# Two-layer graph network with attention over sparse neighbours, and a general fallback

A Trainium2 kernel in raw Bass, and a series of changes to it. Each change is traced through the code, then its result is given.

The kernel works on 4096 nodes in 32 tiles of 128 rows. The sync queue loads the node rows and the adjacency tiles; the tensor engine turns tiles, forms node products and codes the adjacency; the vector engine finds neighbours, scores them and forms softmax weights; the scalar engine does the activations and shares the copies out of PSUM with the vector engine. In the main loop the tensor, vector and scalar engines each run their own list of steps for `i` in `range(T + 6)`, with different stages of several tiles in flight at once. Order between engines comes only from semaphores: a `Signal` counts increments per tile, and `wait(eng, t)` asks for the count that tile `t` completes. PSUM banks such as `bL`, `bW`, `bO` and `bB` are shared by several stages, and a flag starts a general path when the sparse form does not apply.

## The inputs

The reference program's inputs, by name, type and shape:

~~~text
x: float32 [4096, 256]
adj: float32 [4096, 4096]
L0_gnn_weight: float32 [256, 256]
L0_gnn_bias: float32 [256]
L0_gnn_node_w: float32 [256, 1]
L0_gnn_edge_w: float32 [256, 256]
L1_gnn_W: float32 [256, 256]
~~~

## The kernel

This version passes the check below. Parts that the changes do not touch are left out, as marked.

~~~python
from contextlib import ExitStack
import concourse.bass as bass
from concourse import mybir
F32 = mybir.dt.float32
BF16 = mybir.dt.bfloat16
I32 = mybir.dt.int32
U32 = mybir.dt.uint32
ALU = mybir.AluOpType
ACT = mybir.ActivationFunctionType
AX = mybir.AxisListType
P = 128
N = 4096
D = 256
T = N // P
KC = D // P
SC = 512
NS = N // SC
NEG_BIG = -9000000000000000.0
EPS = 1e-5
BLK = 256
NBLK = N // BLK
KD = 5
TOP = 16
L = TOP + 4 + 2
LO = L - KD
K2 = 3
L2 = L - K2 + 1
LC = L2 + 1 + L + 1
# ... lines 29 to 34 left out
AHEAD = 4
assert AHEAD <= 5
DRING = 6
CRING = 18
NOWHERE = 1.0e15
F16 = mybir.dt.float16
MIDDLE = 2048
LC2 = 2 * L2 + 1
RROWS = 6
BATCH = 2
NB = T // BATCH
LB = 8
CH = KD + 1
SLOTS = 6
RING = 6
LEAD = 3
ABUF = 3
ADIAG = 3
OFTEN = 3
GRP = 8
GROUPS = [(0, 8), (8, 15), (15, 22), (22, 30), (30, 32)]
SOON = 20
FREE = GROUPS[2][1] * P
BASE = (135 + NBLK - 1) * BLK
PRE, FIRST, THREE = 6, 3, 4
EARLY, TWO = PRE + FIRST * THREE, PRE + FIRST * 2
class Signal:
    def __init__(self, sem, per=1):
        self.sem, self.per = sem, per
    def by(self, ins):
        return ins.then_inc(self.sem, 1)
    def wait(self, eng, t, k=None):
        eng.wait_ge(self.sem, t * self.per + (self.per if k is None else k))
def edge_path(nc, block, signals, flagged, flag, x, adj, w0, bias, node_w, edge_w, w1, out, table0, table1):
    adj_t = adj.rearrange("(t p) n -> t p n", p=P)
# ... lines 70 to 74 left out
    with ctx:
        def sb(name, shape, dt=F32):
            return ctx.enter_context(nc.sbuf_tensor(name, shape, dt))
        def bank(name):
            return ctx.enter_context(nc.psum_tensor(name, [P, SC], F32))
        def sem(name):
            return signals.enter_context(nc.semaphore(name))
        def sig(name, per=1):
            return Signal(sem(name), per)
        X = sb("X", [P, T, D])
        G = sb("G", [P, T, D])
        A = sb("A", [P, ABUF, N])
        AH = A[:].bitcast(BF16).rearrange("p b (n two) -> p b n two", two=2)[:, :, :, 1]
        HJ = sb("HJ", [P, SLOTS, CH, D])
        W = sb("W", [P, LB, TOP + 8])
        VAL = sb("VAL", [P, T, L])
        PEN = sb("PEN", [P, LB, L])
        DEG = sb("DEG", [P, T])
        CUM = sb("CUM", [P, LB, LO])
        HALF = sb("HALF", [P, T])
        NEGC = sb("NEGC", [P, T])
        NBR = sb("NBR", [P, T, CH], U32)
        ROW = sb("ROW", [P, T])
        SQ = sb("SQ", [P, T, 2])
        NATT = sb("NATT", [P, T])
        MV = sb("MV", [P, T, 2])
        VE = sb("VE", [P, GRP, 2])
# ... lines 102 to 104 left out
        RSTD = sb("RSTD", [P, T])
        NEGM = sb("NEGM", [P, T])
        DINV = sb("DINV", [P, T])
        MZ = sb("MZ", [P, KC, D])
        NW = sb("NW", [P, D])
        NL = sb("NL", [P, T])
        HT = sb("HT", [P, 2, KC, P])
        W0 = sb("W0", [P, KC, D])
        W1 = sb("W1", [P, KC, D])
        BIAS = sb("BIAS", [P, D])
# ... lines 115 to 126 left out
        POW = sb("POW", [P, NBLK, P], BF16)
        C2 = sb("C2", [P, 2, BLK])
        PT = sb("PT", [P, BATCH, TOP + 2], U32)
        RES = sb("RES", [P, BATCH, TOP])
        EI = sb("EI", [P, BATCH, L], U32)
        WI = sb("WI", [P, BATCH, L], I32)
        WN = sb("WN", [P, BATCH, L], I32)
        DV = sb("DV", [P, BATCH, KD])
        PLC = sb("PLC", [P, BATCH, LO])
        LST = sb("LST", [P, T, LC])
        DIST = sb("DIST", [P, 2, P])
        R = sb("R", [P, RING, P])
        RT = sb("RT", [P, RING, P])
        MAT = sb("MAT", [P, RING, LO])
# ... lines 141 to 144 left out
        SD = sb("SD", [P, RING, KD])
        SO = sb("SO", [P, 2])
        SM = sb("SM", [P, 2, LO])
        SR = sb("SR", [P, 2, L + 1])
        MS = sb("MS", [P, 2])
        EX = sb("EX", [P, 2, L + 1])
# ... lines 151 to 153 left out
        WE = sb("WE", [P, 2])
        DG = sb("DG", [P, 2, CH, P])
        ZT = sb("ZT", [P, 2, KC, P])
        st = sb("st", [P, 2, 6])
        junk = sb("junk", [P, N // 2], BF16)
        JF = junk[:].bitcast(F32)
        EW = JF[:, 0:KC * D].rearrange("p (c n) -> p c n", c=KC)
        EWT = JF[:, KC * D:].rearrange("p (c n) -> p c n", c=KC)
        zs = sb("zs", [P, 8])
        badm, badn = DIST[:, 0, 0:T], DIST[:, 1, 0:T]
        bC = [bank("code0"), bank("code1")]
        bL, bG, bB, bW, bZ, bO = (bank(n) for n in ("lists", "g_rows", "by_row", "at_edges", "z", "o"))
        PL = bL[:, 0:LO + 1 + L]
        WT, BR = bW[:, 0:LO], bW[:, 64:64 + LO]
        PFX = bL[:, 256:256 + BATCH]
        FROW = bL[0:1, 384:384 + P]
        ZROW, ZALL, ZSUM = bW[0:1, 384:384 + P], bW[:, 264:265], bO[:, 272:273]
        TP, PP = [b[:, 0:D] for b in (bZ, bO, bB)], [bB[:, D:2 * D], bG[:, 0:D]]
        bT, bP, bY = (bZ, bW), (bO, bB), (bG, bL)
        YD, YS, Y2 = prod, C2, JF.rearrange("p (b d) -> p b d", b=4)[:, 0:2, :]
        OT = JF.rearrange("p (b d) -> p b d", b=4)[:, 2:4, :]
        AF = A[:].rearrange("p b n -> p (b n)")
        fresh = [0]
        def af(n):
            fresh[0] += n
            assert fresh[0] <= ABUF * N
            return AF[:, fresh[0] - n:fresh[0]]
        MK = af(T * L2).rearrange("p (t k) -> p t k", t=T)
        CUM2 = af(T * L2).rearrange("p (t k) -> p t k", t=T)
# ... lines 183 to 195 left out
        EA = af(SOON * D).rearrange("p (s d) -> p s d", s=SOON)
        YA = af(2 * D).rearrange("p (b d) -> p b d", b=2)
        HJF = HJ[:].rearrange("p s c d -> p (s c) d")
# ... lines 199 to 209 left out
        ve0, sq0, rstd0, negm0 = (sig(n) for n in ("var0", "root0", "rstd0", "negmean0"))
        h0, xb, turned0, ht0, g_ps, g_sb, logit = (sig(n) for n in ("h0", "x_plus_bias", "h0_turned", "h0T_kept", "g_product", "g_kept", "node_logit"))
        stored0 = [sem(f"table0_stored{i}") for i in range(T // GRP)]
        node = sem("node_softmax_steps")
        code, top8, cleared, found, checked = sig("coded"), sig("top8"), sig("top8_cleared"), sig("found"), sig("squares_summed", 2)
        dec = Signal(sem("decoded"), 12 + BATCH)
        count, nbrd, half = sig("counted"), sig("nbr_direct"), sig("half")
        prefix, place = sig("prefix"), Signal(sem("placed"), 3)
        dist, rmat, listed = sig("distance"), sig("rows_matrix"), sig("listed")
        match, jr, nbr, row, rtm = (sig(n) for n in ("match", "nbr_summed", "nbr", "edge_row", "edge_matrix"))
        gath = [sem(f"gathered{i}") for i in range(SLOTS)]
        gexp, score, scm, srow = sig("g_at_edges"), sig("scores", CH), sig("score_placed"), sig("scores_by_row")
# ... lines 222 to 237 left out
        end_d, end_p = sem("flag_dve"), sem("flag_turned")
        ysum, yd, turned1, y_ps, y_sb, o1_ps, o1_sb, o_add = (sig(n) for n in ("direct_summed", "y_summed", "y_turned", "y_product", "y_kept", "o1_product", "o1_kept", "o1_added"))
        stored = [sem(f"out_stored{i}") for i in range(2)]
        NGRP = T // GRP
        def late(i):
            if i < THREE:
                return range(PRE + FIRST * i, PRE + FIRST * (i + 1))
            t = EARLY + (i - THREE) // 2
            return range(t, min(t + 1, T)) if i % 2 == 0 else range(0)
        def product_in(t):
            return PP[t % 2] if t < TWO else PP[0]
        def turned_in(t):
            return TP[t % 2] if t < EARLY else TP[2]
        @block.sync
        def _(sp):
            sp.dma_start(EW, edge_w.rearrange("(c p) n -> p c n", p=P)).then_inc(in_e, 16)
            for i in range(NGRP):
                g = slice(i * GRP, (i + 1) * GRP)
                sp.dma_start(X[:, g, :], x_t[:, g, :]).then_inc(in_x[i], 16)
                if i == 0:
                    sp.dma_start(NW[:], node_w.rearrange("n o -> o n").broadcast_to([P, D])).then_inc(in_n, 16)
                    sp.dma_start(BIAS[:], bias.rearrange("(o n) -> o n", o=1).broadcast_to([P, D])).then_inc(in_n, 16)
            def load(t):
                if t >= ABUF:
                    code.wait(sp, t - ABUF)
                    checked.wait(sp, t - ABUF)
                sp.dma_start(A[:, t % ABUF, :], adj_t[t]).then_inc(in_a[t % ABUF], 16)
# ... lines 265 to 328 left out
        def _(v):
            V = nc.vector
# ... lines 331 to 341 left out
            v.wait_ge(edge_prod, 1)
            V.tensor_copy(JF[:, KC * D:], bZ[:]).then_inc(edge_prod, 1)
            def v_stat(t):
                if t % GRP == 0:
                    v.wait_ge(in_x[t // GRP], 16)
                stat0.by(V.bn_stats(st[:, t % 2, :], X[:, t, :]))
                stat0.wait(v, t)
                aggr0.by(V.bn_aggr(MV[:, t, :], st[:, t % 2, :]))
            def roots0(i):
                gs = slice(i * GRP, (i + 1) * GRP)
                sq0.wait(v, i)
                rstd0.by(V.reciprocal(RSTD[:, gs], SQ0[:, i, :]))
                rstd0.wait(v, i)
                negm0.by(V.scalar_tensor_tensor(NEGM[:, gs], MV[:, gs, 0], -1.0, RSTD[:, gs], ALU.mult, ALU.mult))
            def keep_ht(t):
                turned0.wait(v, t)
                if t >= 2:
                    g_ps.wait(v, t - 2)
                ht0.by(V.tensor_copy(HT[:, t % 2].rearrange("p c n -> p (c n)"), turned_in(t)))
            def top(t):
                code.wait(v, t)
                if t % BATCH == 0 and t >= LB:
                    dec.wait(v, t // BATCH - LB // BATCH)
                top8.by(V.max(W[:, t % LB, 0:8], bC[t % 2][:, 0:BLK]))
            def clear(t):
                top8.wait(v, t)
                cleared.by(V.match_replace(C2[:, t % 2, :], W[:, t % LB, 0:8], bC[t % 2][:, 0:BLK], 0.0))
            def rest(t):
                cleared.wait(v, t)
                found.by(V.max(W[:, t % LB, 8:16], C2[:, t % 2, :]))
            def decode(b):
# ... lines 373 to 375 left out
                WB = W[:, ls, :]
                WU = WB.bitcast(U32)
# ... lines 378 to 411 left out
            def positions(b):
                ts = slice(b * BATCH, (b + 1) * BATCH)
                ls = slice(b * BATCH % LB, b * BATCH % LB + BATCH)
                prefix.wait(v, b)
                place.by(V.tensor_tensor(PLC[:], CUM[:, ls, :], PFX.unsqueeze(2).broadcast_to([P, BATCH, LO]), ALU.add))
                half.wait(v, b)
                place.by(V.scalar_tensor_tensor(NEGC[:, ts], PFX, -1.0, HALF[:, ts], ALU.mult, ALU.subtract))
                place.wait(v, b, 1)
                place.by(V.tensor_tensor(LST[:, ts, L2 - LO:L2], PLC[:], VAL[:, ts, KD:L], ALU.mult))
            def rows_matrix(t):
                dist.wait(v, t)
                if t >= RING:
                    wt_ps.wait(v, t - RING)
                rmat.by(V.tensor_scalar(R[:, t % RING, :], DIST[:, t % 2, :], HALF[:, t:t + 1], None, ALU.is_le))
            def matches(t):
                listed.wait(v, t)
                match.by(V.tensor_scalar(MAT[:, t % RING, :], PL[:, 0:LO], par1[:], None, ALU.is_equal))
                row.by(V.tensor_scalar(ROW[:, t:t + 1], PL[:, LO:LO + 1], -float(t * P), None, ALU.add))
            def neighbours(t):
                match.wait(v, t)
                jr.by(V.tensor_tensor_reduce(out=tl[:], in0=PL[:, LO + 1 + KD:], in1=MAT[:, t % RING, :], scale=1.0, scalar=0.0,
                                             op0=ALU.mult, op1=ALU.add, accum_out=js[:]))
            def last_neighbour(t):
                jr.wait(v, t)
                nbr.by(V.tensor_scalar(NBR[:, t, KD:CH], js[:], float(BASE), float(N), ALU.add, ALU.min))
            def edge_matrix(t, signal):
                row.wait(v, t)
                signal.by(V.tensor_scalar(RT[:, t % RING, :], col1[:], ROW[:, t:t + 1], None, ALU.is_equal))
            def direct_score(t, k):
                n = CH * t + k
                if k == 0:
                    v.wait_ge(gath[t % SLOTS], 16 * CH * (t // SLOTS + 1))
                    g_sb.wait(v, t)
                if n < 2:
                    logit.wait(v, T - 1)
                if n >= 2:
                    v.wait_ge(score.sem, n - 1)
                score.by(V.tensor_tensor_reduce(out=prod[:, n % 2], in0=G[:, t, 0:D], in1=HJ[:, t % SLOTS, k, :], scale=1.0, scalar=0.0,
                                                op0=ALU.mult, op1=ALU.add, accum_out=SD[:, t % RING, k:k + 1]))
            def edge_score(t):
                n = CH * t + KD
                gexp.wait(v, t)
                v.wait_ge(score.sem, n - 1)
                score.by(V.tensor_tensor_reduce(out=prod[:, n % 2], in0=bG[:, 0:D], in1=HJ[:, t % SLOTS, KD, :], scale=1.0, scalar=0.0,
                                                op0=ALU.mult, op1=ALU.add, accum_out=SO[:, t % 2:t % 2 + 1]))
            def place_score(t):
                score.wait(v, t)
                scm.by(V.tensor_scalar(SM[:, t % 2, :], MAT[:, t % RING, :], SO[:, t % 2:t % 2 + 1], None, ALU.mult))
            def mask(t):
                if t >= 2:
                    expd.wait(v, t - 2)
                smask.by(V.tensor_tensor(SR[:, t % 2, 0:KD], PEN[:, t % LB, 0:KD], SD[:, t % RING, :], ALU.subtract))
                srow.wait(v, t)
                smask.by(V.tensor_tensor(SR[:, t % 2, KD:L], PEN[:, t % LB, KD:L], BR, ALU.subtract))
            def row_max(t):
                smask.wait(v, t)
                smax.by(V.tensor_reduce(MS[:, t % 2:t % 2 + 1], SR[:, t % 2, :], AX.X, ALU.min))
            def diagonal(t, k):
                if k == ADIAG:
                    expd.wait(v, t)
                    if t >= 2:
                        zt_ps.wait(v, t - 2)
                diag.by(V.tensor_scalar(DG[:, t % 2, k, :], ident[:], EX[:, t % 2, k:k + 1], None, ALU.mult))
            def edge_weight(t):
                wt_ps.wait(v, t)
                wedge.by(V.tensor_tensor_reduce(out=tl[:], in0=WT, in1=MAT[:, t % RING, :], scale=1.0, scalar=0.0,
                                                op0=ALU.mult, op1=ALU.add, accum_out=WE[:, t % 2:t % 2 + 1]))
            def weighted_matrix(t):
                wedge.wait(v, t)
                diag.by(V.tensor_scalar(DG[:, t % 2, KD, :], RT[:, t % RING, :], WE[:, t % 2:t % 2 + 1], None, ALU.mult))
            def inverse(t):
                expd.wait(v, t)
                inv.by(V.reciprocal(rs[:, t % 4:t % 4 + 1], es[:, t % 4:t % 4 + 1]))
            def row_scale(t):
                inv.wait(v, t)
                if t == 0:
                    v.wait_ge(node, 9)
                rscale.by(V.tensor_tensor(rsn[:, t % 2:t % 2 + 1], rs[:, t % 4:t % 4 + 1], NATT[:, t:t + 1], ALU.mult))
            def attended(t):
                o_ps.wait(v, t)
                rscale.wait(v, t)
                if t % 4 == 0:
                    xb.wait(v, t // 4)
                x1.by(V.scalar_tensor_tensor(X[:, t, :], bO[:, 0:D], rsn[:, t % 2:t % 2 + 1], X[:, t, :], ALU.mult, ALU.add))
            def stats1(t):
                x1.wait(v, t)
                stat1.by(V.bn_stats(st[:, t % 2, :], X[:, t, :]))
            def means1(t):
                stat1.wait(v, t)
                aggr1.by(V.bn_aggr(MV[:, t, :], st[:, t % 2, :]))
            def norm_a(i):
                a, b = GROUPS[i]
                aggr1.wait(v, b - 1)
                V.tensor_scalar_add(VE[:, 0:b - a, 0], MV[:, a:b, 1], EPS)
                ve1.by(V.tensor_scalar_add(VE[:, 0:b - a, 1], DEG[:, a:b], 1.0))
# ... lines 507 to 515 left out
            def variance0(i):
                aggr0.wait(v, (i + 1) * GRP - 1)
                ve0.by(V.tensor_scalar_add(VE0[:, i, :], MV[:, i * GRP:(i + 1) * GRP, 1], EPS))
            for i in range(NGRP):
# ... lines 520 to 524 left out
                if i == 0:
                    v.wait_ge(edge_prod, 3)
                    V.tensor_copy(MZ[:].rearrange("p c n -> p (c n)"), bO[:]).then_inc(edge_prod, 1)
                    for k in range(NBLK):
                        ins = V.tensor_scalar(POW[:, k, :], ident[:], float(BLK << k), None, ALU.mult)
# ... lines 530 to 541 left out
            def lists(t):
                matches(t)
                neighbours(t)
                last_neighbour(t)
                edge_matrix(t, rtm)
# ... lines 547 to 568 left out
            def add_bias(i):
                ts = slice(4 * i, 4 * i + 4)
                v.wait_ge(in_n, 32)
                h0.wait(v, 4 * i + 3)
                xb.by(V.tensor_tensor(X[:, ts, :], X[:, ts, :], BIAS[:].unsqueeze(1).broadcast_to([P, 4, D]), ALU.add))
            def node_step(i):
                if i == 0:
                    logit.wait(v, T - 1)
                    V.reduce_max(zs[:, 0:1], NL[:], AX.X).then_inc(node, 1)
                if i == 1:
                    v.wait_ge(node, 2)
                    V.reduce_max(zs[0:1, 1:2], ZROW, AX.X).then_inc(node, 1)
                if i == 2:
                    v.wait_ge(node, 4)
                    V.tensor_scalar_mul(zs[:, 2:3], ZALL, -1.0).then_inc(node, 1)
                if i == 4:
                    v.wait_ge(node, 7)
                    V.reciprocal(zs[:, 5:6], ZSUM).then_inc(node, 1)
                    v.wait_ge(node, 8)
                    V.tensor_scalar_mul(NATT[:], NATT[:], zs[:, 5:6]).then_inc(node, 1)
            def stream():
                step = lambda k: p_dve.wait(v, 0, k)
# ... lines 591 to 624 left out
            def rows2(t):
                n = (HIGH2[t] - LOW2[t] + 1) * P
                dist2.wait(v, t)
                if t >= 2:
                    listed2.wait(v, t - 2)
                rmat2.by(V.tensor_scalar(R2[:, t % 2, 0:n], DIST2[:, t % 2, 0:n], HALF2[:, t:t + 1], None, ALU.is_le))
# ... lines 631 to 646 left out
            def edges2(t):
                n = HIGH2[t] - LOW2[t] + 1
                row2.wait(v, t)
                if t >= 2:
                    y_ps.wait(v, t - 2)
                rt2.by(V.tensor_tensor(RT2S[:, t % 2, 0:n * P].rearrange("p (c n) -> p c n", c=n), col1[:].unsqueeze(1).broadcast_to([P, n, P]),
                                       ROW2[:, t % RROWS, 0:n].unsqueeze(2).broadcast_to([P, n, P]), ALU.is_equal))
# ... lines 654 to 668 left out
            def flag_all():
                v.wait_ge(end_p, 1)
                V.reduce_max(zs[0:1, 7:8], FROW, AX.X).then_inc(end_d, 1)
                v.wait_ge(end_d, 8)
                V.tensor_copy(flag[0:1, :], zs[0:1, 7:8]).then_inc(flagged, 1)
            for i in range(T + 6):
# ... lines 675 to 685 left out
                    neighbours(i)
                if 0 <= i - T - 2 < AHEAD:
                    lists2(i - T - 2)
                if w:
                    direct_score(i - 2, 0)
                if u:
                    last_neighbour(i)
                if z:
                    row_scale(i - 5)
                for t in late(i)[0:2]:
                    keep_ht(t)
                if w:
                    direct_score(i - 2, 1)
                if w:
                    direct_score(i - 2, 2)
                if u:
                    edge_matrix(i, rtm)
                if w:
                    direct_score(i - 2, 3)
                if f:
                    top(i + LEAD)
                if w:
                    direct_score(i - 2, 4)
                if f:
                    clear(i + LEAD)
                if w:
                    edge_score(i - 2)
                if i > 1 and i % BATCH == BATCH - 1 and i + 1 < T:
                    positions((i + 1) // BATCH)
                if i == 2:
                    node_step(i)
                if w:
                    place_score(i - 2)
                for k in range(ADIAG, KD):
                    if c:
                        diagonal(i - 3, k)
                for t in late(i)[2:3]:
                    keep_ht(t)
                if f:
                    rest(i + LEAD)
                if z:
                    attended(i - 5)
                if c:
                    inverse(i - 3)
                    edge_weight(i - 3)
                if z:
                    stats1(i - 5)
                if c:
                    weighted_matrix(i - 3)
                if 1 < i < T - 1:
                    rows_matrix(i + 1)
                if z:
                    means1(i - 5)
                for n, (_, b) in enumerate(GROUPS):
                    if b == i - 4:
                        norm_a(n)
                if i != 2:
                    node_step(i)
                if i < T // 4:
                    add_bias(i)
                if 0 <= i - T - 1 < AHEAD:
                    rows2(i - T - 1)
                for n, (_, b) in enumerate(GROUPS):
                    if b == i - (5 if b < T else 4):
                        norm_b(n)
                if f and (i + LEAD) % BATCH == BATCH - 1:
                    decode((i + LEAD) // BATCH)
# ... lines 753 to 792 left out
        def _(a):
            S_ = nc.scalar
            def squares(t, j):
                if j == 0:
                    a.wait_ge(in_a[t % ABUF], 16 * (t // ABUF + 1))
                if 2 * t + j >= 1:
                    a.wait_ge(checked.sem, 2 * t + j)
                checked.by(S_.activation(junk[:], A[:, t % ABUF, j * (N // 2):(j + 1) * (N // 2)], ACT.Square, accum_out=SQ[:, t, j:j + 1]))
            def g_keep(t):
                g_ps.wait(a, t)
                a.wait_ge(stored0[t // GRP], 16)
                logit.wait(a, t)
                g_sb.by(S_.copy(G[:, t, :], product_in(t)))
            def distance(t):
                place.wait(a, t // BATCH, 2)
                if t >= 2:
                    rmat.wait(a, t - 2)
                dist.by(S_.activation(DIST[:, t % 2, :], epos[:, 0:P], ACT.Abs, bias=NEGC[:, t:t + 1]))
            def distance2(t):
                n = (HIGH2[t] - LOW2[t] + 1) * P
                if t == 0:
                    negc2.wait(a, 0)
                if t >= 2:
                    rmat2.wait(a, t - 2)
                dist2.by(S_.activation(DIST2[:, t % 2, 0:n], epos[:, 0:n], ACT.Abs, bias=NEGC2[:, t:t + 1]))
            def exponent(t):
                smax.wait(a, t)
                if t >= 2:
                    inv.wait(a, t - 2)
                    diag.wait(a, t - 2)
                    diag_a.wait(a, t - 2)
                    wt_ps.wait(a, t - 2)
                expd.by(S_.activation(EX[:, t % 2, :], SR[:, t % 2, :], ACT.Exp, bias=MS[:, t % 2:t % 2 + 1], scale=-1.0, accum_out=es[:, t % 4:t % 4 + 1]))
            def diagonal(t, k):
                if k == 0:
                    expd.wait(a, t)
                    if t >= 2:
                        zt_ps.wait(a, t - 2)
                diag_a.by(S_.activation(DG[:, t % 2, k, :], ident[:], ACT.Relu, scale=EX[:, t % 2, k:k + 1]))
            def keep_z(t):
                zt_ps.wait(a, t)
                if t >= 2:
                    o_ps.wait(a, t - 2)
                zt_sb.by(S_.copy(ZT[:, t % 2].rearrange("p c n -> p (c n)"), bZ[:, 0:D]))
            def next_h(t):
                for n, (b, _) in enumerate(GROUPS):
                    if b == t:
                        nm1.wait(a, n)
                h1.by(S_.activation(G[:, t, 0:D], X[:, t, :], ACT.Relu, bias=NEGM[:, t:t + 1], scale=RSTD[:, t:t + 1]))
                for b, e in GROUPS:
                    if t == e - 1:
                        h1.wait(a, t)
                        a.dma_start(t1_t[:, b:e, :], G[:, b:e, 0:D]).then_inc(stored1[e > GROUPS[2][1]], 16)
            a.wait_ge(c_dve, 1)
            S_.copy(HJ[:].rearrange("p s c d -> p (s c) d"), prod[:, 0:1, :].broadcast_to([P, SLOTS * CH, D])).then_inc(c_hj, 1)
            for i in range(NGRP):
                ve0.wait(a, i)
                sq0.by(S_.activation(SQ0[:, i, :], VE0[:, i, :], ACT.Sqrt))
                negm0.wait(a, i)
                for t in range(i * GRP, (i + 1) * GRP):
                    h0.by(S_.activation(G[:, t, 0:D], X[:, t, :], ACT.Relu, bias=NEGM[:, t:t + 1], scale=RSTD[:, t:t + 1]))
            squared = 0
            def squares_next(k):
                nonlocal squared
                for _ in range(min(k, 2 * T - squared)):
                    squares(squared // 2, squared % 2)
                    squared += 1
# ... lines 860 to 862 left out
            squares_next(1)
            for t in range(PRE):
                g_keep(t)
                if t % 2 == 0:
                    squares_next(1)
            def node_exp(i):
                if i == 3:
                    a.wait_ge(node, 5)
                    S_.activation(NATT[:], NL[:], ACT.Exp, bias=zs[:, 2:3], accum_out=zs[:, 3:4]).then_inc(node, 1)
            made = 0
            ready = 0
            for i in range(T + 6):
                if 1 <= i < 3:
                    distance(i + 1)
                if 0 <= i - 3 < T:
                    exponent(i - 3)
                    for k in range(ADIAG):
                        diagonal(i - 3, k)
                squares_next(1)
                if i < THREE:
                    g_keep(late(i)[0])
                squares_next(1)
                if 3 <= i < T - 1:
                    distance(i + 1)
                for t in late(i)[1 if i < THREE else 0:]:
                    g_keep(t)
                node_exp(i)
                if 0 <= i - 4 < T:
                    keep_z(i - 4)
                for _ in range(3 if i + LEAD >= T else 1):
                    if made < ready:
                        next_h(made)
                        made += 1
                for n, (b, e) in enumerate(GROUPS):
                    if e == i - 4:
# ... lines 898 to 900 left out
                        ve1.wait(a, n)
                        sq1.by(S_.activation(RT2[:, 0:e - b], VE[:, 0:e - b], ACT.Sqrt))
                    if e == i - 5:
                        ready = e
# ... lines 905 to 909 left out
            for t in range(T + 1):
                if t + AHEAD + 2 < T:
                    distance2(t + AHEAD + 2)
                if t < T:
                    turned1.wait(a, t)
                    if t >= 2:
                        o1_ps.wait(a, t - 2)
                    y_sb.by(S_.copy(ZT[:, t % 2].rearrange("p c n -> p (c n)"), bT[t % 2][:, 0:D]))
                if t >= 1:
                    n = t - 1
                    o1_ps.wait(a, n)
                    if n >= 2:
                        o_add.wait(a, n - 2)
                    o1_sb.by(S_.activation(Y2[:, n % 2, :], bP[n % 2][:, 0:D], ACT.Relu, scale=DINV[:, n:n + 1]))
        @block.tensor
        def _(pe):
            MM = nc.tensor.matmul
            pe.wait_ge(c_dve, 7)
            pe.wait_ge(in_e, 16)
            for k in range(KC):
                for d in range(KC):
                    mm = nc.tensor.transpose(bZ[:, d * D + k * P:d * D + (k + 1) * P], EW[:, k, d * P:(d + 1) * P], ident[:])
            mm.then_inc(edge_prod, 1)
            pe.wait_ge(edge_prod, 2)
            for k in range(KC):
                for d in range(KC):
                    mm = MM(bO[:, k * D:(k + 1) * D], EWT[:, d, k * P:(k + 1) * P], EWT[:, d, :], start=d == 0, stop=d == KC - 1)
            mm.then_inc(edge_prod, 1)
            pe.wait_ge(edge_prod, 4)
            pe.wait_ge(in_n, 32)
            pe.wait_ge(c_pow, 1)
            def turn0(t):
                h0.wait(pe, t)
                if t >= 2:
                    ht0.wait(pe, t - 2)
                if t >= EARLY:
                    g_sb.wait(pe, t - 1)
                for c in range(KC):
                    mm = nc.tensor.transpose(turned_in(t)[:, c * P:(c + 1) * P], G[:, t, c * P:(c + 1) * P], ident[:])
                turned0.by(mm)
            def product0(t):
                ht0.wait(pe, t)
                if t >= 2:
                    g_sb.wait(pe, t - 2 if t < TWO else t - 1)
                for c in range(KC):
                    mm = MM(product_in(t), HT[:, t % 2, c, :], MZ[:, c, :], start=c == 0, stop=c == KC - 1)
                g_ps.by(mm)
            def codes(t):
                pe.wait_ge(in_a[t % ABUF], 16 * (t // ABUF + 1))
                if t >= 2:
                    cleared.wait(pe, t - 2)
                MM(bC[t % 2][:, 0:BLK], ones_row[:], iota_row[:], start=True, stop=False)
                for k in range(NBLK):
                    mm = MM(bC[t % 2][:, 0:BLK], POW[:, k, :], AH[:, t % ABUF, (NBLK - 1 - k) * BLK:(NBLK - k) * BLK], start=False, stop=k == NBLK - 1)
                code.by(mm)
            def prefixes(b):
                count.wait(pe, b)
                if b >= 1:
                    row.wait(pe, b * BATCH - 1)
                    jr.wait(pe, b * BATCH - 1)
                prefix.by(MM(PFX, below[:], CUM[:, b * BATCH % LB:b * BATCH % LB + BATCH, LO - 1], start=True, stop=True))
            def to_edges2(t):
                rmat2.wait(pe, t)
# ... lines 973 to 977 left out
                for k in range(HIGH2[t] - LOW2[t] + 1):
                    mm = MM(PL2[t % 2][:, k, :], R2[:, t % 2, k * P:(k + 1) * P], L16[:, t, :], start=True, stop=True)
                listed2.by(mm)
            def to_edges(t):
                rmat.wait(pe, t)
                place.wait(pe, t // BATCH)
                if t >= 1:
                    row.wait(pe, t - 1)
                    jr.wait(pe, t - 1)
                listed.by(MM(PL, R[:, t % RING, :], LST[:, t, L2 - LO:L2 + 1 + L], start=True, stop=True))
            def g_edges(t):
                g_sb.wait(pe, t if t else TWO - 1)
                if t >= 1:
                    score.wait(pe, t - 1)
                gexp.by(MM(bG[:, 0:D], R[:, t % RING, :], G[:, t, 0:D], start=True, stop=True))
            def by_row(t):
                scm.wait(pe, t)
                rtm.wait(pe, t)
                if t >= 1:
                    smask.wait(pe, t - 1)
                    wedge.wait(pe, t - 1)
                else:
                    pe.wait_ge(node, 5)
                srow.by(MM(BR, RT[:, t % RING, :], SM[:, t % 2, :], start=True, stop=True))
            def to_weights(t):
                expd.wait(pe, t)
                if t >= 1:
                    wedge.wait(pe, t - 1)
                wt_ps.by(MM(WT, R[:, t % RING, :], EX[:, t % 2, KD:L], start=True, stop=True))
            def weighted(t):
                diag.wait(pe, t)
                diag_a.wait(pe, t)
                if t >= 1:
                    zt_sb.wait(pe, t - 1)
                for d in range(KC):
                    for c in range(CH):
                        mm = MM(bZ[:, d * P:(d + 1) * P], HJ[:, t % SLOTS, c, d * P:(d + 1) * P], DG[:, t % 2, c, :], start=c == 0, stop=c == CH - 1)
                zt_ps.by(mm)
            def attended(t):
                zt_sb.wait(pe, t)
                if t >= 1:
                    x1.wait(pe, t - 1)
                else:
                    pe.wait_ge(node, 8)
                for d in range(KC):
                    mm = MM(bO[:, 0:D], ZT[:, t % 2, d, :], W0[:, d, :], start=d == 0, stop=d == KC - 1)
                o_ps.by(mm)
            for n in range(LEAD):
                codes(n)
            turn0(0)
            turn0(1)
            prefixes(0)
            to_edges(0)
            to_edges(1)
            for t in range(PRE):
                product0(t)
                if t + 2 < PRE:
                    turn0(t + 2)
            for i in range(T + 6):
                if i == 1:
                    prefixes(1)
                if 2 <= i < T:
                    to_edges(i)
                if i == 5:
                    pe.wait_ge(in_w, 32)
                for t in late(i)[0:2]:
                    turn0(t)
                if i + LEAD < T:
                    codes(i + LEAD)
                if i == T:
                    p_dve.wait(pe, 0, 12)
                    MM(TOT2, ones[:], CUM2[:, :, L2 - 1], start=True, stop=True)
                    MM(PFX2, below[:], CUM2[:, :, L2 - 1], start=True, stop=True).then_inc(p_ps, 1)
                if 0 <= i - 2 < T:
                    g_edges(i - 2)
                if 0 <= i - 3 < T and i < T:
                    to_weights(i - 3)
                if i > 1 and i % BATCH == BATCH - 1 and i + 1 < T:
                    prefixes((i + 1) // BATCH)
                if i == 1:
                    pe.wait_ge(node, 1)
                    MM(ZROW, zs[:, 0:1], ident[:], start=True, stop=True).then_inc(node, 1)
                if i == 2:
                    pe.wait_ge(node, 3)
                    MM(ZALL, ones[0:1, :], zs[0:1, 1:2], start=True, stop=True).then_inc(node, 1)
                if i == 4:
                    pe.wait_ge(node, 6)
                    MM(ZSUM, ones[:], zs[:, 3:4], start=True, stop=True).then_inc(node, 1)
                if 0 <= i - 5 < T:
                    attended(i - 5)
                for t in late(i):
                    product0(t)
                    if t + 2 in late(i):
                        turn0(t + 2)
                if 0 <= i - 4 < T:
                    weighted(i - 4)
                if 0 <= i - 3 < T and i >= T:
                    to_weights(i - 3)
                if 0 <= i - 2 < T:
                    by_row(i - 2)
                if 0 <= i - T - 1 < AHEAD:
                    to_edges2(i - T - 1)
                if i == T + 3:
                    pe.wait_ge(end_d, 7)
                    MM(FROW, zs[:, 6:7], ident[:], start=True, stop=True).then_inc(end_p, 1)
            def gathered_sum(t):
                if t >= 2:
                    yd.wait(pe, t - 2)
                rt2.wait(pe, t)
                for c in range(LOW2[t], HIGH2[t] + 1):
                    pe.wait_ge(gc[c % CRING], 16 * (c // CRING + 1))
                    k = c - LOW2[t]
                    mm = MM(bY[t % 2][:, 0:D], RT2S[:, t % 2, k * P:(k + 1) * P], HJF[:, DRING * (K2 - 1) + c % CRING, :], start=c == LOW2[t], stop=c == HIGH2[t])
                y_ps.by(mm)
            def turn1(t):
# ... lines 1093 to 1115 left out
    def __init__(self, sem, per=0, base=0):
        self.sem, self.per, self.base, self.n = sem, per, base, 0
    def done(self, ins):
        self.n += 1
        ins.then_inc(self.sem, 1)
    def at(self, turn, k):
        return turn * self.per + (self.base + k)
    def link(self, eng, turn, ins):
        self.done(ins)
        eng.wait_ge(self.sem, self.at(turn, self.n))
def general_path(nc, block, flagged, flag, x, adj, w0, bias, node_w, edge_w, w1, out, table):
# ... lines 1127 to 1129 left out
    with ExitStack() as ctx:
        def sb(name, shape, dt=F32):
            return ctx.enter_context(nc.sbuf_tensor("general_" + name, shape, dt))
        def ps(name):
            return ctx.enter_context(nc.psum_tensor("general_" + name, [P, SC], F32))
        def sem(name):
            return ctx.enter_context(nc.semaphore(name))
        X = sb("X", [P, T, D])
        QT = sb("QT", [P, KC, N])
        SUP = sb("SUP", [P, T, D])
        AT = sb("AT", [P, N])
        S = sb("S", [P, N])
        PT = sb("PT", [P, 2, SC])
        W0 = sb("W0", [P, KC, D])
        EW = sb("EW", [P, KC, D])
        W1 = sb("W1", [P, KC, D])
        NW = sb("NW", [P, KC])
        BIAS = sb("BIAS", [P, D])
# ... lines 1148 to 1153 left out
        Z = sb("Z", [P, T])
        NATT = sb("NATT", [P, T])
        DI = sb("DI", [P, T])
# ... lines 1157 to 1302 left out
        def _(a):
            a.wait_ge(flagged, 1)
            wanted = a.value_load(flag[0:1, 0:1])
            with a.If(wanted > 0):
                a.sem_inc(g_begin, 1)
                a.wait_ge(g_begin, 5)
                with a.Fori(0, T) as t:
                    a.wait_ge(dsem[0], t * D1 + 6)
                    nc.scalar.activation(c1(4), c1(3), ACT.Sqrt).then_inc(asem[0], 1)
                    a.wait_ge(psem[0], t * P1 + 1)
                    nc.scalar.copy(hT[:].rearrange("p c n -> p (c n)"), psT[0][:, 0:D]).then_inc(asem[0], 1)
                    a.wait_ge(psem[0], t * P1 + 2)
                    nc.scalar.copy(QT[:, :, bass.ds(t * P, P)], psQ[:, 0:D].rearrange("p (c n) -> p c n", c=KC)).then_inc(asem[0], 1)
                a.wait_ge(dsem[1], 2)
                nc.scalar.activation(NATT[:], Z[:], ACT.Exp, bias=c1(8), accum_out=c1(9)).then_inc(asem[1], 1)
                with a.Fori(0, T) as t:
                    a.wait_ge(dsem[2], t * D2 + D2 + 28)
                    nc.scalar.activation(S[:], S[:], ACT.Exp, bias=c1(8), accum_out=c1(9)).then_inc(asem[2], 1)
                    for g in range(NS):
                        a.wait_ge(psem[2], t * P2 + 8 + g + 1)
                        nc.scalar.copy(PT[:, g % 2, :], psT[g % 2][:]).then_inc(asem[2], 1)
                    a.wait_ge(dsem[2], t * D2 + D2 + 39)
                    nc.scalar.activation(c1(4), c1(3), ACT.Sqrt).then_inc(asem[2], 1)
                    a.wait_ge(dsem[2], t * D2 + D2 + 42)
                    nc.scalar.activation(c1(14), c1(13), ACT.Sqrt).then_inc(asem[2], 1)
                with a.Fori(0, T) as t:
                    for g in range(NS):
                        a.wait_ge(psem[3], t * P3 + P3 + g + 1 + (g > 0) * (g - 1))
                        nc.scalar.copy(PT[:, g % 2, :], psT[g % 2][:]).then_inc(asem[3], 1)
                    a.wait_ge(psem[3], t * P3 + P3 + 17)
                    nc.scalar.copy(hT[:].rearrange("p c n -> p (c n)"), psT[0][:, 0:D]).then_inc(asem[3], 1)
            a.nop()
        @block.tensor
# ... lines 1336 to 1343 left out
                def turn(src):
                    for c in range(KC):
                        mm = nc.tensor.transpose(psT[0][:, c * P:(c + 1) * P], src[:, c * P:(c + 1) * P], ident[:])
                    return mm
# ... lines 1348 to 1360 left out
                def transposes(src, g):
                    for k in range(SC // P):
                        b = g * (SC // P) + k
                        mm = nc.tensor.transpose(psT[g % 2][:, k * P:(k + 1) * P], src[:, b * P:(b + 1) * P], ident[:])
                    return mm
                def products(g):
                    for k in range(SC // P):
                        b = g * (SC // P) + k
                        mm = nc.tensor.matmul(psO[:, 0:D], PT[:, g % 2, k * P:(k + 1) * P], SUP[:, b, :], start=b == 0, stop=b == T - 1)
                    return mm
# ... lines 1371 to 1409 left out
def build(nc, x, adj, w0, bias, node_w, edge_w, w1, out):
    with ExitStack() as ctx:
        flag = ctx.enter_context(nc.sbuf_tensor("flag", [P, 1], I32))
        table0 = nc.dram_tensor("h0_rows", [N + 1, D], F32, kind="Internal").ap()
        table1 = nc.dram_tensor("h1_rows", [N + 1, D], F32, kind="Internal").ap()
        signals = ctx.enter_context(ExitStack())
        flagged = ctx.enter_context(nc.semaphore("flagged"))
# ... lines 1417 to 1419 left out
_INS = ["x", "adj", "L0_gnn_weight", "L0_gnn_bias", "L0_gnn_node_w", "L0_gnn_edge_w", "L1_gnn_W"]
def kernel(**inputs):
# ... lines 1422 to 1427 left out
    for name in _INS:
        a = _np.ascontiguousarray(inputs[name])
        arrays[f"in_{name}_dram"] = a
        args.append(nc.dram_tensor(f"in_{name}_dram", a.shape, _mybir.dt.from_np(a.dtype), kind="ExternalInput").ap())
    args.append(nc.dram_tensor("out_0_dram", (N, D), _mybir.dt.float32, kind="ExternalOutput").ap())
# ... lines 1433 to 1436 left out
~~~

## The check

Each version is built for the chip and then run in the instruction-level simulator with its race detector on. The run must end, and the outputs must be finite and agree with the reference within bounds. A version can fail by a data race (a PSUM bank conflict among them), a semaphore race, a deadlock, NaN or inf, wrong values, a read of memory that it has not written, or a refusal by the build. The simulator fills memory that was never written with NaN and refuses most reads of bytes that still belong to an earlier tile.

## Change 1, to the kernel above

~~~diff
--- before.py
+++ after.py
@@ -996,8 +996,6 @@
                 if t >= 1:
                     smask.wait(pe, t - 1)
                     wedge.wait(pe, t - 1)
-                else:
-                    pe.wait_ge(node, 5)
                 srow.by(MM(BR, RT[:, t % RING, :], SM[:, t % 2, :], start=True, stop=True))
             def to_weights(t):
                 expd.wait(pe, t)
@@ -1017,8 +1015,6 @@
                 zt_sb.wait(pe, t)
                 if t >= 1:
                     x1.wait(pe, t - 1)
-                else:
-                    pe.wait_ge(node, 8)
                 for d in range(KC):
                     mm = MM(bO[:, 0:D], ZT[:, t % 2, d, :], W0[:, d, :], start=d == 0, stop=d == KC - 1)
                 o_ps.by(mm)
~~~

The change removes two first-tile waits on the tensor engine: `node` at 5 in `by_row(0)` and `node` at 8 in `attended(0)`. Two things are to be checked: whether `node_step(2)` has read `ZALL` before `by_row(0)` writes `BR` in the same bank `bW`, and whether `node_step(4)` has read `ZSUM` before `attended(0)` writes `bO`.

In the vector engine's turn `i == 2`, `node_step(i)` stands ahead of `place_score(i - 2)`. It reads `ZALL` in `bW`; `place_score(0)` then raises `scm` to 1. `by_row(0)` keeps `scm.wait(pe, t)`, which asks for 1, before writing `BR`. The Trainium skill's PSUM page calls the vector queue a strict FIFO, so this count stands behind the `ZALL` read.

`node_step(4)`, near the end of the vector engine's turn 4, reads `ZSUM` and then itself waits for `node` at 8, so every later vector instruction follows that read. `attended(0)` is issued in the tensor engine's turn 5, after `to_weights(2)`, whose `expd.wait(pe, t)` needs `exponent(2)`, hence `row_max(2)` and `mask(2)`. `mask(2)` waits for `srow` of tile 2, which `by_row(2)` gives only after `place_score(2)` in the vector engine's turn 4. No line from there to `node_step(4)` calls `mask`, so `mask(2)` runs behind the `ZSUM` read, and `bO` is written later still. Removing waits closes no circle.

Verdict: it passes the check.

Result: the version passed the check.

## Change 2, to the kernel above

~~~diff
--- before.py
+++ after.py
@@ -57,7 +57,7 @@
 FREE = GROUPS[2][1] * P
 BASE = (135 + NBLK - 1) * BLK
 PRE, FIRST, THREE = 6, 3, 4
-EARLY, TWO = PRE + FIRST * THREE, PRE + FIRST * 2
+EARLY = PRE + FIRST * THREE
 class Signal:
     def __init__(self, sem, per=1):
         self.sem, self.per = sem, per
@@ -168,7 +168,7 @@
         PFX = bL[:, 256:256 + BATCH]
         FROW = bL[0:1, 384:384 + P]
         ZROW, ZALL, ZSUM = bW[0:1, 384:384 + P], bW[:, 264:265], bO[:, 272:273]
-        TP, PP = [b[:, 0:D] for b in (bZ, bO, bB)], [bB[:, D:2 * D], bG[:, 0:D]]
+        TP, PP = [b[:, 0:D] for b in (bZ, bO, bB)], bB[:, D:2 * D]
         bT, bP, bY = (bZ, bW), (bO, bB), (bG, bL)
         YD, YS, Y2 = prod, C2, JF.rearrange("p (b d) -> p b d", b=4)[:, 0:2, :]
         OT = JF.rearrange("p (b d) -> p b d", b=4)[:, 2:4, :]
@@ -244,8 +244,6 @@
                 return range(PRE + FIRST * i, PRE + FIRST * (i + 1))
             t = EARLY + (i - THREE) // 2
             return range(t, min(t + 1, T)) if i % 2 == 0 else range(0)
-        def product_in(t):
-            return PP[t % 2] if t < TWO else PP[0]
         def turned_in(t):
             return TP[t % 2] if t < EARLY else TP[2]
         @block.sync
@@ -692,7 +690,7 @@
                     last_neighbour(i)
                 if z:
                     row_scale(i - 5)
-                for t in late(i)[0:2]:
+                for t in late(i)[0:2 if i else 3]:
                     keep_ht(t)
                 if w:
                     direct_score(i - 2, 1)
@@ -719,7 +717,7 @@
                 for k in range(ADIAG, KD):
                     if c:
                         diagonal(i - 3, k)
-                for t in late(i)[2:3]:
+                for t in late(i)[2:3] if i else ():
                     keep_ht(t)
                 if f:
                     rest(i + LEAD)
@@ -736,6 +734,8 @@
                     rows_matrix(i + 1)
                 if z:
                     means1(i - 5)
+                for t in late(i)[4:]:
+                    keep_ht(t)
                 for n, (_, b) in enumerate(GROUPS):
                     if b == i - 4:
                         norm_a(n)
@@ -802,7 +802,7 @@
                 g_ps.wait(a, t)
                 a.wait_ge(stored0[t // GRP], 16)
                 logit.wait(a, t)
-                g_sb.by(S_.copy(G[:, t, :], product_in(t)))
+                g_sb.by(S_.copy(G[:, t, :], PP))
             def distance(t):
                 place.wait(a, t // BATCH, 2)
                 if t >= 2:
@@ -878,14 +878,18 @@
                     exponent(i - 3)
                     for k in range(ADIAG):
                         diagonal(i - 3, k)
+                if i == 0:
+                    for t in late(i):
+                        g_keep(t)
                 squares_next(1)
-                if i < THREE:
+                if 1 <= i < THREE:
                     g_keep(late(i)[0])
                 squares_next(1)
                 if 3 <= i < T - 1:
                     distance(i + 1)
-                for t in late(i)[1 if i < THREE else 0:]:
-                    g_keep(t)
+                if i > 0:
+                    for t in late(i)[1 if i < THREE else 0:]:
+                        g_keep(t)
                 node_exp(i)
                 if 0 <= i - 4 < T:
                     keep_z(i - 4)
@@ -949,10 +953,10 @@
                 turned0.by(mm)
             def product0(t):
                 ht0.wait(pe, t)
-                if t >= 2:
-                    g_sb.wait(pe, t - 2 if t < TWO else t - 1)
+                if t >= 1:
+                    g_sb.wait(pe, t - 1)
                 for c in range(KC):
-                    mm = MM(product_in(t), HT[:, t % 2, c, :], MZ[:, c, :], start=c == 0, stop=c == KC - 1)
+                    mm = MM(PP, HT[:, t % 2, c, :], MZ[:, c, :], start=c == 0, stop=c == KC - 1)
                 g_ps.by(mm)
             def codes(t):
                 pe.wait_ge(in_a[t % ABUF], 16 * (t // ABUF + 1))
@@ -986,7 +990,7 @@
                     jr.wait(pe, t - 1)
                 listed.by(MM(PL, R[:, t % RING, :], LST[:, t, L2 - LO:L2 + 1 + L], start=True, stop=True))
             def g_edges(t):
-                g_sb.wait(pe, t if t else TWO - 1)
+                g_sb.wait(pe, t)
                 if t >= 1:
                     score.wait(pe, t - 1)
                 gexp.by(MM(bG[:, 0:D], R[:, t % RING, :], G[:, t, 0:D], start=True, stop=True))
@@ -1034,13 +1038,17 @@
                 if t + 2 < PRE:
                     turn0(t + 2)
             for i in range(T + 6):
+                if i == 0:
+                    for t in late(i):
+                        turn0(t)
+                        product0(t)
                 if i == 1:
                     prefixes(1)
                 if 2 <= i < T:
                     to_edges(i)
                 if i == 5:
                     pe.wait_ge(in_w, 32)
-                for t in late(i)[0:2]:
+                for t in late(i)[0:2] if i > 0 else ():
                     turn0(t)
                 if i + LEAD < T:
                     codes(i + LEAD)
@@ -1065,7 +1073,7 @@
                     MM(ZSUM, ones[:], zs[:, 3:4], start=True, stop=True).then_inc(node, 1)
                 if 0 <= i - 5 < T:
                     attended(i - 5)
-                for t in late(i):
+                for t in late(i) if i > 0 else ():
                     product0(t)
                     if t + 2 in late(i):
                         turn0(t + 2)
~~~

The change keeps every node product in one half of `bB`, dropping `bG` and `TWO`, and moves the turns, products and copies of `late(0)` earlier. Two things are to be checked: whether each `product0(t)` writes `PP` only after `g_keep(t - 1)` has read it, and whether the new orders at `i == 0` on the three engines let every `ht0`, `turned0` and `g_sb` wait be met.

`product0(t)` now has `g_sb.wait(pe, t - 1)` for every `t >= 1`, a count of `t`. `g_keep` runs in tile order, first `range(PRE)` and then each `late(i)`, and raises `g_sb` once per copy of `PP`. A count of `t` therefore means that tiles 0 to `t - 1` have left `PP`. Turned tiles below 18 lie in `bZ` and `bO`; from 18 on, in the other half of `bB`, `turn0` waits for `g_sb` of `t - 1`, and `product0` for `ht0` of `t`. `bG` holds no product now, so `g_edges(0)` needs only tile 0 of `G`.

At `i == 0` the tensor engine issues `turn0` and `product0` for tiles 6, 7 and 8, then `codes(3)`. The vector engine issues `keep_ht(6)`, `keep_ht(7)` and `keep_ht(8)` ahead of `top(3)`, which waits for `code`. These need `turned0` of the same tile and `g_ps` of tiles 4, 5 and 6, all issued earlier. The scalar engine's `g_keep(6)` to `g_keep(8)` precede that turn's `squares_next(1)`. Each tile's wait is met by the step before it.

Verdict: it passes the check.

Result: the version passed the check.

## Change 3, on top of change 2

~~~diff
--- before.py
+++ after.py
@@ -717,7 +717,7 @@
                 for k in range(ADIAG, KD):
                     if c:
                         diagonal(i - 3, k)
-                for t in late(i)[2:3] if i else ():
+                for t in late(i)[2:3]:
                     keep_ht(t)
                 if f:
                     rest(i + LEAD)
@@ -730,12 +730,12 @@
                     stats1(i - 5)
                 if c:
                     weighted_matrix(i - 3)
+                for t in late(i)[3:4]:
+                    keep_ht(t)
                 if 1 < i < T - 1:
                     rows_matrix(i + 1)
                 if z:
                     means1(i - 5)
-                for t in late(i)[4:]:
-                    keep_ht(t)
                 for n, (_, b) in enumerate(GROUPS):
                     if b == i - 4:
                         norm_a(n)
~~~

The change drops the `if i else ()` condition from the `late(i)[2:3]` loop and replaces the `late(i)[4:]` loop with an earlier one over `late(i)[3:4]`. Two things are to be checked: whether `keep_ht` runs exactly once for each tile of every `late(i)`, and whether the `ht0` count that `product0(t)` awaits stands for the copy of tile `t` into `HT`.

`late(0)` is `range(6, 9)`. At `i == 0` the slice `late(i)[0:2 if i else 3]` already calls `keep_ht` for tiles 6, 7 and 8; `late(i)[2:3]` now calls it for tile 8 again. For other `i` the two slices give each tile once. `late(i)[3:4]` is always empty, since no `late(i)` holds more than three tiles.

Each call raises `ht0` by one. Tiles 0 to 5 give 6, and turn 0 gives 4, so the count is 10 with nine tiles copied. `product0(9)` in the tensor engine's turn 1 waits for exactly 10, before `keep_ht(9)` has run. Waits ahead of `turn0(9)` cannot stand for that copy, because `keep_ht(9)` itself waits for `turned0` of tile 9. Those after it are `ht0` of tile 8, `cleared` of tile 2 and `node` at 1, which the vector engine has given by the end of turn 0, `h0` of tile 10 and `g_sb` of tile 8 from the scalar engine, and the load of adjacency tile 4.

So the matmul may read `HT[:, 1]` while `keep_ht(9)` has yet to write it or is writing it, and nothing orders the two: a data race on `HT`.

Verdict: it fails with a data race.

Result: the version failed with a data race.

~~~text
RaceCondition: Single-core race (core 0)
READ(HT) without proper synchronization with prior op WRITE(HT) which is DVE instruction #279, but this READ is only synchronized with DVE instructions through #271.
Prior Instruction I-1868 : DVE TensorCopy wait:S[g_product]>=8 out=[dt.float32@HT_set+256:[[512, 128], [1, 256]]] in=[dt.float32@o_set:[[512, 128], [1, 256]]]  update:S[h0T_kept]++1
Current Instruction I-6789 :  PE Matmult wait:S[g_kept]>=9 out=[dt.float32@by_row_set+256:[[512, 128], [1, 256]]] in=[dt.float32@MZ_set:[[512, 128], [1, 256]], dt.float32@HT_set+256:[[512, 128], [1, 128]]] start_tensor_calc=True stop_tensor_calc=False tile_size=(128, 128) tile_position=(0, 0) 
~~~

## Change 4, on top of change 2

~~~diff
--- before.py
+++ after.py
@@ -734,8 +734,6 @@
                     rows_matrix(i + 1)
                 if z:
                     means1(i - 5)
-                for t in late(i)[4:]:
-                    keep_ht(t)
                 for n, (_, b) in enumerate(GROUPS):
                     if b == i - 4:
                         norm_a(n)
@@ -1021,8 +1019,6 @@
                 zt_sb.wait(pe, t)
                 if t >= 1:
                     x1.wait(pe, t - 1)
-                else:
-                    pe.wait_ge(node, 8)
                 for d in range(KC):
                     mm = MM(bO[:, 0:D], ZT[:, t % 2, d, :], W0[:, d, :], start=d == 0, stop=d == KC - 1)
                 o_ps.by(mm)
@@ -1062,6 +1058,9 @@
                     to_weights(i - 3)
                 if i > 1 and i % BATCH == BATCH - 1 and i + 1 < T:
                     prefixes((i + 1) // BATCH)
+                if i in (1, 2, 4):
+                    row.wait(pe, i)
+                    jr.wait(pe, i)
                 if i == 1:
                     pe.wait_ge(node, 1)
                     MM(ZROW, zs[:, 0:1], ident[:], start=True, stop=True).then_inc(node, 1)
~~~

The change removes the `late(i)[4:]` loop and the `node` wait in `attended(0)`, and adds `row` and `jr` waits before the three node matmuls. Two things are to be checked: whether `node_step(4)` has read `ZSUM` before `attended(0)` writes `bO`, and whether the vector engine can reach `row` and `jr` of tile `i` without a result the tensor engine issues after those waits.

`attended(0)` is issued in the tensor engine's turn 5, after `to_weights(2)`. That step's `expd.wait(pe, t)` stands for `exponent(2)`, which needs `row_max(2)` and so `mask(2)`. `mask(2)` needs `by_row(2)`, hence `place_score(2)` in the vector engine's turn 4, and no line between there and `node_step(4)` calls it. `node_step(4)` waits for its own `node` count of 8 after reading `ZSUM`, so `mask(2)` follows the read and `bO` is written after both.

At `i == 1`, `prefixes(1)` has already waited for `row` and `jr` of tile 1. At 2 and 4, `matches(i)` needs `listed` from `to_edges(i)`, issued at the head of the same tensor turn, and `neighbours(i)` needs only `match`. `neighbours(i)` stands ahead of that vector turn's `direct_score`, `top` and `place_score`. The turns before it need `code` of tiles 4 and 6, turned tiles 11 and 17, `ZROW` and `wt_ps` of tile 0, all from earlier tensor turns; `mask(1)` needs `by_row(1)`, from turn 3. Both counts arrive. The removed loop ran over an empty slice.

Verdict: it passes the check.

Result: the version passed the check.

## Change 5, on top of change 4

~~~diff
--- before.py
+++ after.py
@@ -167,7 +167,7 @@
         WT, BR = bW[:, 0:LO], bW[:, 64:64 + LO]
         PFX = bL[:, 256:256 + BATCH]
         FROW = bL[0:1, 384:384 + P]
-        ZROW, ZALL, ZSUM = bW[0:1, 384:384 + P], bW[:, 264:265], bO[:, 272:273]
+        ZROW, ZALL, ZSUM = FROW, bL[:, 264:265], bL[:, 272:273]
         TP, PP = [b[:, 0:D] for b in (bZ, bO, bB)], bB[:, D:2 * D]
         bT, bP, bY = (bZ, bW), (bO, bB), (bG, bL)
         YD, YS, Y2 = prod, C2, JF.rearrange("p (b d) -> p b d", b=4)[:, 0:2, :]
@@ -710,8 +710,6 @@
                     edge_score(i - 2)
                 if i > 1 and i % BATCH == BATCH - 1 and i + 1 < T:
                     positions((i + 1) // BATCH)
-                if i == 2:
-                    node_step(i)
                 if w:
                     place_score(i - 2)
                 for k in range(ADIAG, KD):
@@ -737,8 +735,7 @@
                 for n, (_, b) in enumerate(GROUPS):
                     if b == i - 4:
                         norm_a(n)
-                if i != 2:
-                    node_step(i)
+                node_step(i)
                 if i < T // 4:
                     add_bias(i)
                 if 0 <= i - T - 1 < AHEAD:
@@ -998,8 +995,6 @@
                 if t >= 1:
                     smask.wait(pe, t - 1)
                     wedge.wait(pe, t - 1)
-                else:
-                    pe.wait_ge(node, 5)
                 srow.by(MM(BR, RT[:, t % RING, :], SM[:, t % 2, :], start=True, stop=True))
             def to_weights(t):
                 expd.wait(pe, t)
~~~

The change moves `ZROW`, `ZALL` and `ZSUM` into `bL`, puts `node_step(2)` at the later common place, and drops the `node` wait in `by_row(0)`. Two things are to be checked: whether `node_step` reads from `bL` are kept apart from the next `to_edges` or `prefixes` write to that bank, and whether `by_row(0)` needs no `node` ordering for `bW`.

`node_step(2)` now stands behind `rows_matrix(3)` in the vector engine's turn 2 and reads `ZALL` in `bL`. `to_edges(3)` writes that bank next, waiting for `rmat` of tile 3, `place` of batch 1, and `row` and `jr` of tile 2, all issued ahead of the read: a fault, but in tensor turn 3. `by_row(0)` writes `bW`, which holds no node value now, so it needs no `node` wait.

Turn 1 breaks sooner. `prefixes(1)` writes `PFX` in `bL`, and `positions(1)` reads it twice, for `PLC` and `NEGC`. The tensor engine then writes `ZROW`, in the same bank. Its waits on the vector engine in between are `ht0` of tiles 7 and 8, `cleared` of tile 2, `row` and `jr` of tile 1, which `prefixes(1)` had already awaited, and `node` at 1. `positions(1)` needs `prefixes(1)`, issued after `product0(8)` and so after `keep_ht(8)`; no line from there to `decode(1)` calls it, so it follows `node_step(0)`.

No wait covers its reads. Partition 0 lies in their first quadrant, and the Trainium skill's PSUM page counts any such overlap as a collision.

Verdict: it fails with a data race.

Result: the version failed with a data race.

~~~text
PsumBankConflict: PSUM bank conflict (core 0): PE WRITE(lists) and the earlier DVE READ(lists) both use PSUM bank 2, partitions 0-31, and nothing orders them: the earlier instruction is DVE instruction #275 and engine PE is only synchronized with DVE instructions through #270. Two engines may not access one 2048-byte PSUM bank within the same 32-partition quadrant at the same time, reads included and whether or not their bytes overlap (here partitions 0-127 on DVE and 0-0 on PE): the bank is one single-ported RAM per partition and the hardware does not arbitrate. On trn2 the NEFF runs to completion and NRT reports TRAINIUM_NC_ERROR_TYPE_PSUM_COLLISION (NRT_EXEC_COMPLETED_WITH_ERR, code 1004), a colliding read can return corrupted data and a colliding Activation or DVE write is mostly dropped; measured for every pairing of a PE write, an Activation read or write and a DVE read or write in one block, clean across quadrants and across banks. Order the two with a semaphore wait, or put them on different banks. (neuron-cc's scheduler fences such pairs, in a pass concourse does not run; Tile serializes the accesses to each PSUM bank.)
[cut]
~~~

## Change 6, on top of change 4

~~~diff
--- before.py
+++ after.py
@@ -1058,9 +1058,6 @@
                     to_weights(i - 3)
                 if i > 1 and i % BATCH == BATCH - 1 and i + 1 < T:
                     prefixes((i + 1) // BATCH)
-                if i in (1, 2, 4):
-                    row.wait(pe, i)
-                    jr.wait(pe, i)
                 if i == 1:
                     pe.wait_ge(node, 1)
                     MM(ZROW, zs[:, 0:1], ident[:], start=True, stop=True).then_inc(node, 1)
~~~

The change removes the `row` and `jr` waits that stand before the node matmuls at `i` of 1, 2 and 4. Two things are to be checked: whether the matmuls into `ZROW`, `ZALL` and `ZSUM` touch no bank that `matches` or `neighbours` may still be reading, and whether the remaining waits order the `ZSUM` read in `node_step(4)` before `attended(0)` writes `bO`.

`matches` and `neighbours` read `PL`, a slice of `bL`. `ZROW` and `ZALL` are slices of `bW`, and `ZSUM` is one of `bO`, so the node matmuls touch no bank that those two read. `to_edges` and `prefixes`, which do write `bL`, keep their own `row` and `jr` waits. Within `bW`, `ZALL` is written after `node` reaches 3, which `node_step(1)` gives on reading `ZROW`. In `bO`, the last turned tile is 17; `product0(17)` in tensor turn 3 waits for its `ht0`, a turn before `ZSUM` is written.

`attended(0)` comes in tensor turn 5, behind `to_weights(2)` and its `expd.wait(pe, t)`. `exponent(2)` needs `row_max(2)`, which needs `mask(2)`, which waits for `by_row(2)` and so for `place_score(2)` in vector turn 4. No line from `place_score(2)` to `node_step(4)` calls `mask`, so `mask(2)` follows `node_step(4)`, whose second instruction has waited for `node` at 8, the completed `ZSUM` read. `bO` is therefore written after it. Removing waits adds no circle.

Verdict: it passes the check.

Result: the version passed the check.

## Change 7, on top of change 2

~~~diff
--- before.py
+++ after.py
@@ -734,8 +734,6 @@
                     rows_matrix(i + 1)
                 if z:
                     means1(i - 5)
-                for t in late(i)[4:]:
-                    keep_ht(t)
                 for n, (_, b) in enumerate(GROUPS):
                     if b == i - 4:
                         norm_a(n)
@@ -1000,8 +998,6 @@
                 if t >= 1:
                     smask.wait(pe, t - 1)
                     wedge.wait(pe, t - 1)
-                else:
-                    pe.wait_ge(node, 5)
                 srow.by(MM(BR, RT[:, t % RING, :], SM[:, t % 2, :], start=True, stop=True))
             def to_weights(t):
                 expd.wait(pe, t)
~~~

The change removes the `late(i)[4:]` loop on the vector engine and the wait for `node` at 5 in `by_row(0)`. Two things are to be checked: whether `scm` and `rtm` of tile 0 place the `ZALL` read in `node_step(2)` before the `BR` write to `bW`, and whether every tile of `late(i)` still gets its `keep_ht`.

`rtm` of tile 0 says only that `edge_matrix` has filled `RT`. `scm` of tile 0 comes from `place_score(0)`, which the vector engine can issue only through `place_score(i - 2)` at `i == 2`. There the lines `if i == 2:` and `node_step(i)` stand just ahead of it, and `node_step(2)` is the reader of `ZALL`. The Trainium skill's PSUM page states that the vector queue is a strict FIFO, so `scm` at 1 stands behind that read, and `by_row(0)` still has `scm.wait(pe, t)`. `ZALL` itself was written earlier in the same tensor turn, and matmuls complete in program order. `ZROW`, the other node value in `bW`, was read before `node` reached 3. `attended(0)` keeps its wait for `node` at 8.

`late(i)` holds three tiles for `i` of 0 to 3, covering 6 to 17, and afterwards at most one, on even turns. At `i == 0` the first slice takes all three and the second is `()`; for other `i`, `[0:2]` and `[2:3]` take each tile once, in order. `late(i)[4:]` held nothing, so `ht0` reaches `t + 1` with tile `t`.

Verdict: it passes the check.

Result: the version passed the check.
